# A change to a kernel

A Trainium2 kernel in raw Bass. Each change is traced through the code before it is run; then its result is given, and at the end why.

## The inputs

From the reference program:

~~~python
kernel_name = 'mk_seq_postln_d1_jaxref_r8_38e36b'
~~~

The reference program's inputs, by name, type and shape:

~~~text
L0_attn_x: float32 [32, 256, 128]
L0_attn_in_proj_w: float32 [512, 128]
L0_attn_in_proj_b: float32 [512]
L0_attn_conv_w: float32 [256, 1, 4]
L0_attn_conv_b: float32 [256]
L0_attn_A_log: float32 [256, 16]
L0_attn_B_param: float32 [256, 16]
L0_attn_C_param: float32 [256, 16]
L0_attn_log_dt: float32 [256]
L0_attn_out_proj_w: float32 [128, 256]
L0_attn_out_proj_b: float32 [128]
L0_ffn_shared_w1: float32 [256, 128]
L0_ffn_shared_w2: float32 [128, 256]
L0_ffn_expert_w1: float32 [8, 256, 128]
L0_ffn_expert_w2: float32 [8, 128, 256]
L0_ffn_router_w: float32 [8, 128]
L0_ffn_ln_gamma: float32 [128]
L0_ffn_ln_beta: float32 [128]
~~~

## The kernel

This version passes the check below. Parts that the changes do not touch are left out, as marked.

~~~python
from contextlib import ExitStack
import concourse.bass as bass
from concourse import mybir
F32 = mybir.dt.float32
I32 = mybir.dt.int32
ALU = mybir.AluOpType
ACT = mybir.ActivationFunctionType
AX = mybir.AxisListType
P = 128
BATCH, SEQ, DM = 32, 256, 128
TOK = BATCH * SEQ
DI = 256
NH = DI // P
NST = 16
L = 32
CH = SEQ // L
NC = BATCH * CH
NI = 32
TAPS = 4
BLK = 512
NBLK = TOK // BLK
BB = BLK // SEQ
CB = BLK // L
TB = BLK // P
NT = TOK // P
NE = 8
FF = 256
FH = FF // P
ROW = DM + 1
# ... lines 30 to 43 stand in the diff
        def sem(name):
            return ctx.enter_context(nc.semaphore(name))
        bank = [ctx.enter_context(nc.psum_tensor(f"bank{n}", [P, 512], F32)) for n in range(8)]
        u_reg = sb("u_reg", [P, NH * NI * NC])
# ... lines 48 to 54 stand in the diff
        leave = o_reg[:, :].rearrange("p (h i m) -> p h i m", h=NH, i=NI)
        z_rows = t_reg[:, :].rearrange("p (t w) -> p t w", w=ROW)
        hT = o_reg[:, :].rearrange("p (k n) -> p k n", n=BLK)
        xn = e_reg[:, :].rearrange("p (t d) -> p t d", d=DM)
# ... lines 59 to 61 left out
        acc = [[work[:, 3100 + 512 * (2 * r + h):3100 + 512 * (2 * r + h + 1)] for h in range(NH)]
               for r in range(3)]
# ... lines 64 to 72 stand in the diff
        small = sb("small", [P, 16 + 64 + 64])
        in_b_sb = small[:, 0:4]
# ... lines 75 to 80 left out
        gam = small[:, 112:113]
        bet = small[:, 113:114]
        tap_bias = small[:, 114:116]
        outb = sb("outb", [P, DM])
        ident = sb("ident", [P, P])
        decay = sb("decay", [P, NI])
        first_mask = sb("first_mask", [P, BATCH, CH])
        stats = [sb(f"stats{r}", [P, TB, 6]) for r in range(2)]
        mv = [sb(f"mv{r}", [P, TB, 2]) for r in range(2)]
        rs = [sb(f"rs{r}", [P, 6, TB]) for r in range(2)]
        half_neg = sb("half_neg", [P, TB])
        logits = sb("logits", [P, NE, NT])
        top_p = sb("top_p", [P, NT])
        slot = sb("slot", [P, NT], I32)
        tile_expert = sb("tile_expert", [P, SLOT_TILES], I32)
        sc = u_reg
# ... lines 97 to 104 left out
        pw_f = sc[:, 1280:2304].rearrange("p (h n t) -> p h n t", h=NH, n=NST)
        pw = sc[:, 256:2304]
# ... lines 107 to 118 stand in the diff
        w1T = u_reg[:, 2 * GW:3 * GW]
        w2T = u_reg[:, 3 * GW:4 * GW]
# ... lines 121 to 124 left out
        hs12 = u_reg[:, v0 + 32:v0 + 59]
# ... lines 126 to 155 stand in the diff
        def _(sp):
# ... lines 157 to 160 left out
            for k in range(NBLK):
                if k >= 2:
                    sp.wait_ge(S["a_mm"], k - 1)
                sp.dma_start(xT_sb[k % 2], xT[:, k * BLK:(k + 1) * BLK]).then_inc(S[f"xT_in{k % 2}"], 16)
            for k in range(NBLK):
                if k < 2:
                    sp.wait_ge(S["a_mm"], NBLK - 1 + k)
                else:
# ... lines 169 to 175 stand in the diff
            sp.dma_start(n1[:, 0, :, :], sw1.rearrange("(h p) d -> p h d", p=P)).then_inc(S["w_in"], 16)
            for e in range(NE):
                sp.dma_start(n1[:, 1 + e, :, :], ew1[e].rearrange("(h p) d -> p h d", p=P)).then_inc(S["w_in"], 16)
# ... lines 179 to 206 stand in the diff
            pe.wait_ge(S["params_in"], 16 * NPAR)
# ... lines 208 to 250 left out
            def x2(k):
                pe.wait_ge(S[f"cT_in{k % 2}"], 16 * (k // 2 + 1))
                if k:
                    pe.wait_ge(S["c_gate"], NH * k)
                else:
                    pe.wait_ge(S["b_evac"], 2 * NI)
                for h in range(NH):
                    last = mm(bank[h][:, :], w_in[:, DI + h * P:DI + (h + 1) * P], xT_sb[k % 2], start=True, stop=True)
                last.then_inc(S["c_x2"], 1)
            def project(k):
                pe.wait_ge(S["c_mul"], NH * (k + 1))
                if k >= 2:
# ... lines 263 to 269 stand in the diff
                pe.wait_ge(S["c_z"], TB * (k + 1))
                if k >= 2:
                    pe.wait_ge(S["c_hT"], k - 1)
                for j in range(TB):
                    last = nc.tensor.transpose(bank[4 + k % 2][:, j * P:(j + 1) * P], z_rows[:, TB * k + j, 0:DM],
                                               ident[:, :])
                last.then_inc(S["c_zt"], 1)
            def route(k):
                pe.wait_ge(S["c_hT"], k + 1)
                if k:
                    pe.wait_ge(S["c_lg"], k)
                for j in range(TB):
                    last = mm(bank[6][:, NE * j:NE * (j + 1)], hT[:, k, j * P:(j + 1) * P], w_rt[:, :],
# ... lines 283 to 299 stand in the diff
            for g in range(9):
# ... lines 301 to 332 left out
            pe.wait_ge(S["r_dve"], R_LAST)
# ... lines 334 to 386 stand in the diff
            act.wait_ge(S["params_in"], 16 * NPAR)
            af(dt_, logdt, ACT.Exp).then_inc(S["tb_act"], 1)
# ... lines 389 to 402 stand in the diff
                    act.wait_ge(S["a_conv"], 6 * (k - 1))
                if k >= 3:
                    act.wait_ge(S["a_tr"], NH * (k - 2))
                for h in range(NH):
                    ps = bank[2 * (k % 2) + h][:, :]
                    af(x1p[k % 2][h][:, :, TAPS - 1:], ps.rearrange("p (b t) -> p b t", b=BB), ACT.Identity,
                       bias=in_b_sb[:, h:h + 1]).then_inc(S["a_evac"], 1)
                    af(acc[k % 3][h], ps, ACT.Identity, bias=tap_bias[:, h:h + 1],
                       scale=conv_w_sb[:, h, TAPS - 1:TAPS]).then_inc(S["a_evac"], 1)
# ... lines 412 to 417 stand in the diff
                act.wait_ge(S["a_conv"], 6 * (k + 1))
# ... lines 419 to 428 left out
            def gates(k):
                act.wait_ge(S["c_x2"], k + 1)
                if k >= 2:
                    act.wait_ge(S["c_mul"], NH * (k - 1))
                elif k == 0:
                    act.wait_ge(S["b_y"], NI)
                    act.wait_ge(S["fill_in"], 16 * (SLOT_TILES // FILL + 1))
                for h in range(NH):
                    af(gate[k % 2][h], bank[h][:, :], ACT.Silu, bias=in_b_sb[:, 2 + h:3 + h]).then_inc(S["c_gate"], 1)
# ... lines 438 to 449 stand in the diff
                act.wait_ge(S["w_t"], g + 1)
                both = u_reg[:, 2 * GW:4 * GW]
                af(both[:, 512 * g:512 * (g + 1)], bank[2 + g % 2][:, :], ACT.Copy).then_inc(S["w_c"], 1)
            for k in range(NBLK):
# ... lines 454 to 456 left out
                for h in range(FH):
                    af(h1[k % 2][h], bank[2 * (k % 2) + h][:, :], ACT.Silu).then_inc(S["s_act"], 1)
            def known(v):
# ... lines 460 to 483 stand in the diff
            n_tb = [0]
            def table(ins):
                ins.then_inc(S["tb_dve"], 1)
# ... lines 487 to 492 stand in the diff
            dtb = dt_.rearrange("p (h a) -> p h a", a=1).broadcast_to([P, NH, NST])
            table(v.tensor_tensor(a_, aexp, dtb, ALU.mult))
# ... lines 495 to 505 left out
            table(v.tensor_tensor(flat(pw_f), wide(a_), times(t_fwd), ALU.mult))
            dve.wait_ge(S["tb_act"], 3)
# ... lines 508 to 514 stand in the diff
            table(v.tensor_copy(dsrc.rearrange("p (h n) -> p h n", h=NH), pw_f[:, :, :, L - 1]))
            settled()
            for h in range(NH):
                table(v.tensor_reduce(kpad[:, h, 0:L], ksrc[:, h, :, :].rearrange("p n t -> p t n"), AX.X, ALU.add))
                table(v.transpose(etr[:, h, :, :].rearrange("p n i -> p (n i)"), esrc[:, h, :, :].rearrange("p n t -> p (n t)")))
                table(v.transpose(otr[:, h, :, :].rearrange("p t i -> p (t i)"), osrc[:, h, :, :].rearrange("p t s -> p (t s)")))
# ... lines 521 to 533 stand in the diff
                    v.tensor_copy(enter[rows, h, :, 32 * q + 16 * h:32 * q + 16 * h + 16],
                                  etr[rows, h, :, :].rearrange("p n i -> p i n")).then_inc(S["tb_place_dve"], 1)
# ... lines 536 to 545 left out
            def spread(k):
                dve.wait_ge(S["a_silu"], NH * (k + 1))
# ... lines 548 to 554 stand in the diff
            conv(0)
# ... lines 556 to 571 left out
            def gather(k):
# ... lines 573 to 590 stand in the diff
                if k >= 2:
                    dve.wait_ge(S["c_rs"], k - 1)
# ... lines 593 to 595 left out
            def normalise(k):
                dve.wait_ge(S["c_rs"], k + 1)
# ... lines 598 to 627 stand in the diff
            cnt = rsm[:, 128:136]
# ... lines 629 to 631 left out
            base = rsm[:, 160:168]
            w8 = rsm[:, 168:176]
# ... lines 634 to 639 stand in the diff
                return ap.rearrange("p (e a) -> p e a", a=1).broadcast_to([P, NE, NT])
# ... lines 641 to 667 left out
            r_step(v.tensor_tensor(rt[4], rt[4], over_t(base), ALU.add))
# ... lines 669 to 674 stand in the diff
            r_step(v.tensor_reduce(ef, ej, AX.X, ALU.add))
# ... lines 676 to 699 left out
            for k in range(NBLK):
                dve.wait_ge(S["s_dn"], k + 1)
                xv = xn[:, TB * k:TB * (k + 1), :]
                v.tensor_tensor(xv, bank[4 + k % 2][:, :].rearrange("p (j d) -> p j d", j=TB), xv,
# ... lines 704 to 757 stand in the diff
            g.dma_start(outb[:, :], out_b.rearrange("(a d) -> a d", a=1).broadcast_to([P, DM])).then_inc(S["fill_in"], 16)
            g.memset(work[:, 1024:3096], 0.0).then_inc(S["consts"], 1)
            g.iota(t_rev, pattern=[[-1, L]], base=L - 1, channel_multiplier=0,
                   allow_small_or_imprecise_dtypes=True).then_inc(S["consts"], 1)
            g.iota(t_fwd, pattern=[[1, L]], base=1, channel_multiplier=0,
                   allow_small_or_imprecise_dtypes=True).then_inc(S["consts"], 1)
            g.memset(ident[:, :], 0.0).then_inc(S["consts"], 1)
            g.memset(first_mask[:, :, :], 1.0).then_inc(S["consts"], 1)
            g.memset(half_neg[:, :], -0.5).then_inc(S["consts"], 1)
            pool.wait_ge(S["consts"], 6)
# ... lines 768 to 777 stand in the diff
                    rows = slice(32 * q, 32 * q + 32)
                    g.tensor_copy(leave[rows, h, :, 32 * q:32 * q + 32],
                                  otr[rows, h, :, :].rearrange("p t i -> p i t")).then_inc(S["tb_place_pool"], 1)
            def multipliers(i, r, peel):
                if not peel:
                    pool.wait_ge(S["b_h"], i - 1)
                g.tensor_tensor(decay_row[r], first_mask[:, :, :].rearrange("p b c -> p (b c)"),
# ... lines 785 to 789 left out
            with pool.Fori(1, NI // 2) as j:
# ... lines 791 to 802 stand in the diff
            def multiply(k):
# ... lines 804 to 812 stand in the diff
            pool_chain = sem("pool_chain")
            def chain(ins):
                ins.then_inc(pool_chain, 1)
                n_p[0] += 1
                pool.wait_ge(pool_chain, n_p[0])
            def rstd(k):
# ... lines 819 to 823 left out
                chain(g.tensor_tensor(t[:, 1, :], t[:, 0, :], half_neg[:, :], ALU.pow))
# ... lines 825 to 836 stand in the diff
                rstd(k)
            pool.wait_ge(S["c_z"], TB * NBLK)
# ... lines 839 to 854 stand in the diff
            def scatter(j, r):
                pool.wait_ge(S["d_y"], j + 1)
                g.indirect_dma_start(routed_out, bass.IndirectOffsetOnAxis(ap=zt[r][:, DM:ROW].bitcast(I32), axis=0),
                                     yt[r], None).then_inc(S[f"d_sc{r}"], 16)
            for j in range(SLOT_TILES):
                scatter(j, j % 4)
            for k in range(NBLK):
                pool.wait_ge(S["e_ag"], TB * (k + 1))
                if k >= 2:
# ... lines 864 to 872 stand in the diff
    from concourse.bass_utils import run_bass_kernel_spmd as run
    a = {k: np.asarray(v) for k, v in inputs.items()}
    rows = np.ascontiguousarray(a["L0_attn_x"].reshape(TOK, DM))
# ... lines 876 to 894 left out
~~~

## The check

Each version is built for the chip and then run in the instruction-level simulator with its race detector on. The run must end, and the outputs must be finite and agree with the reference within bounds. A version can fail by a data race, a semaphore race, a deadlock, NaN or inf, wrong values, a read of memory that it has not written, or a refusal by the build. The simulator fills memory that was never written with NaN and refuses most reads of bytes that still belong to an earlier tile. The race detector takes semaphore waits and drains, with what follows from them, as order. Queue order serves between TensorE's matmuls and transposes, except in the row-tile case below; on another engine it does not order a compute instruction's write after an earlier compute instruction's read, whatever the distance. It also counts as data races, when nothing orders them, two engines on one PSUM bank and 32-partition quadrant, reads included; two matmuls from different row tiles of one tiling mode into one bank and quadrant; and two Pool instructions in which different Q7 cores both read or both write the same 16 partitions, the cores being counted from each operand's start partition. A wait on an engine's compute instruction covers its earlier compute instructions. Most reads of SBUF or PSUM bytes last written under another tensor's name are refused, padding included.

## Change 1, to the kernel above

~~~diff
--- before.py
+++ after.py
@@ -30,14 +30,16 @@
 SLOT_TILES = NT + NE
 PADW = SEQ + TAPS - 1
 EPS = 1e-5
+GRP = 8
 FILL = SLOT_TILES // 3
 def build(nc, xT, x, in_wT, in_b, conv_w, conv_b, a_log, b_par, c_par, log_dt, out_wT, out_b,
           sw1, sw2, ew1, ew2, routerT, gamma, beta, out):
     sorted_rows = nc.dram_tensor("sorted_rows", (SLOT_TILES * P, ROW), F32).ap()
     routed_out = nc.dram_tensor("routed_out", (TOK + SLOT_TILES * P, DM), F32).ap()
-    x_tiles = x.rearrange("(k j p) d -> k p j d", j=TB, p=P)
-    out_tiles = out.rearrange("(k j p) d -> k p j d", j=TB, p=P)
-    routed_tiles = routed_out[0:TOK, :].rearrange("(k j p) d -> k p j d", j=TB, p=P)
+    x_tiles = x.rearrange("(k p j) d -> k p j d", j=TB, p=P)
+    out_tiles = out.rearrange("(k p j) d -> k p j d", j=TB, p=P)
+    routed_tiles = routed_out[0:TOK, :].rearrange("(k p j) d -> k p j d", j=TB, p=P)
+    sorted_slots = sorted_rows.rearrange("(p j) w -> p j w", p=P)
     with ExitStack() as ctx:
         def sb(name, shape, dt=F32):
             return ctx.enter_context(nc.sbuf_tensor(name, shape, dt))
@@ -48,7 +50,7 @@
         t_reg = sb("t_reg", [P, NT * ROW])
         e_reg = sb("e_reg", [P, NH * NI * P])
         o_reg = sb("o_reg", [P, NH * NI * P])
-        work = sb("work", [P, 6272])
+        work = sb("work", [P, 7168])
         u_all = u_reg[:, :].rearrange("p (h i c) -> p h i c", h=NH, i=NI)
         toep = t_reg[:, 0:NH * NI * P].rearrange("p (h i m) -> p h i m", h=NH, i=NI)
         enter = e_reg[:, :].rearrange("p (h i m) -> p h i m", h=NH, i=NI)
@@ -64,9 +66,10 @@
         decay_row = [work[:, 1024 + 256 * r:1280 + 256 * r] for r in range(2)]
         states = [work[:, 1536 + 256 * r:1792 + 256 * r] for r in range(2)]
         gate = [[work[:, 1024 + 512 * (2 * r + h):1536 + 512 * (2 * r + h)] for h in range(NH)] for r in range(2)]
-        yT = [[work[:, 3072 + 512 * (2 * r + h):3584 + 512 * (2 * r + h)] for h in range(NH)] for r in range(2)]
-        x_in = [sb(f"x_in{r}", [P, TB, DM]) for r in range(2)]
-        res = [work[:, 5120 + 512 * r:5632 + 512 * r].rearrange("p (j d) -> p j d", j=TB) for r in range(2)]
+        yT = [[work[:, 3072 + 512 * (2 * r + h):3584 + 512 * (2 * r + h)] for h in range(NH)] for r in range(3)]
+        late = sb("late", [P, 2048])
+        x_in = [late[:, 512 * r:512 * r + 512].rearrange("p (j d) -> p j d", j=TB) for r in range(2)]
+        res = [work[:, 6144 + 512 * r:6656 + 512 * r].rearrange("p (j d) -> p j d", j=TB) for r in range(2)]
         w_in = sb("w_in", [P, 2 * DI])
         w_out = sb("w_out", [P, NH, DM])
         w_rt = sb("w_rt", [P, NE])
@@ -107,12 +110,12 @@
         esrc = sc[:, 2304:3328].rearrange("p (h n t) -> p h n t", h=NH, n=NST)
         ksrc = sc[:, 3328:4352].rearrange("p (h n t) -> p h n t", h=NH, n=NST)
         kpad = sc[:, 4352:4480].rearrange("p (h t) -> p h t", h=NH)
+        windows = [bass.AP(sc[:, :].tensor, 4352 + 64 * h, [[NH * NI * NC, P], [1, L], [1, L]]) for h in range(NH)]
         osrc = sc[:, 4480:6528].rearrange("p (h t s) -> p h t s", h=NH, s=32)
         dsrc = sc[:, 6528:6560]
         ttr = sc[:, 6592:8640].rearrange("p (h t i) -> p h t i", h=NH, i=NI)
         etr = sc[:, 8640:9664].rearrange("p (h n i) -> p h n i", h=NH, i=NI)
-        otr = sc[:, 9664:11712].rearrange("p (h t i) -> p h t i", h=NH, i=NI)
-        tsrc = sc[:, 11712:13760].rearrange("p (h t s) -> p h t s", h=NH, s=32)
+        otr = late[:, :].rearrange("p (h t i) -> p h t i", h=NH, i=NI)
         GW = (1 + NE) * FF
         nat1 = u_reg[:, 0:GW]
         nat2 = u_reg[:, GW:2 * GW]
@@ -126,30 +129,31 @@
         nhs12 = u_reg[:, v0 + 64:v0 + 91]
         s12 = u_reg[:, v0:v0 + 27]
         rt = [work[:, 512 * n:512 * (n + 1)].rearrange("p (e t) -> p e t", e=NE) for n in range(6)]
-        rsm = sb("rsm", [P, 640])
+        rsm = work[:, 4736:5376]
         lead_mask = work[:, 3072:3584].rearrange("p (e t) -> p e t", e=NE)
         tri = work[:, 3584:3712]
         ones = work[:, 3712:3840]
         h1 = [[u_reg[:, v0 + 128 + 512 * (2 * r + h):v0 + 640 + 512 * (2 * r + h)] for h in range(FH)] for r in range(2)]
-        zt = [sb(f"zt{r}", [P, ROW]) for r in range(4)]
-        hb = [work[:, 128 * r:128 * r + 128] for r in range(2)]
-        ab = [work[:, 256 + 256 * r:512 + 256 * r] for r in range(2)]
-        aT = [work[:, 768 + 256 * r:1024 + 256 * r] for r in range(2)]
-        yt = [work[:, 1280 + 128 * r:1408 + 128 * r] for r in range(4)]
-        yb = [work[:, 2048 + 512 * r:2560 + 512 * r].rearrange("p (j d) -> p j d", j=TB) for r in range(2)]
-        ob = [work[:, 3072 + 512 * r:3584 + 512 * r].rearrange("p (j d) -> p j d", j=TB) for r in range(2)]
+        zt = [z_rows[:, m, :] for m in range(GRP)]
+        ids = sb("ids", [P, GRP], I32)
+        hb = [work[:, 128 * r:128 * r + 128] for r in range(4)]
+        w1s = [work[:, 512 + 256 * r:768 + 256 * r] for r in range(4)]
+        ab = [work[:, 1536 + 256 * r:1792 + 256 * r] for r in range(4)]
+        yt = [work[:, 2560 + 128 * r:2688 + 128 * r] for r in range(GRP)]
+        yb = [work[:, 3584 + 512 * r:4096 + 512 * r].rearrange("p (j d) -> p j d", j=TB) for r in range(4)]
+        ob = [work[:, 5632 + 512 * r:6144 + 512 * r].rearrange("p (j d) -> p j d", j=TB) for r in range(3)]
         fill = work[:, 2048:2048 + FILL * ROW].rearrange("p (j w) -> p j w", w=ROW)
         S = {n: sem(n) for n in (
-            "params_in", "consts", "tb_act", "tb_dve", "tb_zero", "tb_place_act", "tb_place_dve", "tb_place_pool",
+            "params_in", "consts", "tb_act", "tb_dve", "tb_zero", "tb_zero_dve", "tb_place_act", "tb_place_dve", "tb_place_pool",
             "xT_in0", "xT_in1", "a_mm", "a_evac", "a_conv", "a_silu", "a_tr",
             "b_s", "b_y", "b_h", "b_d0", "b_evac",
             "x_in0s", "x_in1s", "cT_in0", "cT_in1", "c_x2", "c_gate", "c_ytr", "c_mul", "c_xb", "c_out", "c_r",
             "c_st", "c_ag", "c_rs", "c_xn", "c_z", "c_zt", "c_hT", "c_l", "c_lg",
             "r_dve", "r_exp", "r_pe", "r_cst", "fill_in", "unused", "scat",
             "w_in", "w_q", "w_t", "w_c", "s_up", "s_act", "s_dn", "s_add",
-            "d_in0", "d_in1", "d_in2", "d_in3", "d_t", "d_h", "d_up", "d_act", "d_t2", "d_at", "d_o", "d_y",
-            "d_sc0", "d_sc1", "d_sc2", "d_sc3",
-            "e_in0", "e_in1", "e_y", "e_st", "e_ag", "e_rs", "e_n", "e_out0", "e_out1")}
+            "d_in0", "d_in1", "d_t", "d_h", "d_w", "d_id", "d_up", "d_act", "d_o", "d_y",
+            *(f"d_sc{m}" for m in range(8)), "e_in0", "e_in1", "e_in2", "e_in3", "e_y", "e_st", "e_ag", "e_rs", "e_n",
+            "e_out0", "e_out1", "e_out2")}
         NPAR = 12
         block = ctx.enter_context(nc.Block())
         @block.sync
@@ -169,7 +173,7 @@
                     sp.wait_ge(S["c_x2"], k - 1)
                     sp.wait_ge(S["c_r"], k - 1)
                 sp.dma_start(xT_sb[k % 2], xT[:, k * BLK:(k + 1) * BLK]).then_inc(S[f"cT_in{k % 2}"], 16)
-                sp.dma_start(x_in[k % 2][:, :, :], x_tiles[k]).then_inc(S[f"x_in{k % 2}s"], 16)
+                sp.dma_start(x_in[k % 2], x_tiles[k]).then_inc(S[f"x_in{k % 2}s"], 16)
             sp.wait_ge(S["c_ytr"], NH * NBLK)
             n1 = nat1.rearrange("p (e h d) -> p e h d", h=FH, d=DM)
             n2 = nat2.rearrange("p (e f) -> p e f", f=FF)
@@ -179,28 +183,30 @@
             sp.dma_start(n2[:, 0, :], sw2).then_inc(S["w_in"], 16)
             sp.dma_start(n2[:, 1:, :], ew2.rearrange("e d f -> d e f")).then_inc(S["w_in"], 16)
             sp.wait_ge(S["scat"], 16 * NT)
-            def load(j, q, r):
+            def load(q, half):
                 if not (isinstance(q, int) and q == 0):
-                    sp.wait_ge(S[f"d_sc{r}"], 16 * q)
-                sp.dma_start(zt[r][:, :], sorted_rows[bass.ds(j * P, P), :]).then_inc(S[f"d_in{r}"], 16)
-            for r in range(4):
-                load(r, 0, r)
-            with sp.Fori(1, SLOT_TILES // 4) as q:
-                for r in range(4):
-                    load(q * 4 + r, q, r)
-            for r in range(4):
-                sp.wait_ge(S[f"d_sc{r}"], 16 * (SLOT_TILES // 4))
-            for k in range(NBLK + 1):
+                    sp.wait_ge(S["d_t"], q * GRP - 4 + 4 * half)
+                    sp.wait_ge(S["d_id"], q * 2 - 1 + half)
+                sp.dma_start(z_rows[:, 4 * half:4 * half + 4, :],
+                             sorted_slots[:, bass.ds(q * GRP + 4 * half, 4), :]).then_inc(S[f"d_in{half}"], 16)
+            load(0, 0)
+            load(0, 1)
+            with sp.Fori(1, SLOT_TILES // GRP) as q:
+                load(q, 0)
+                load(q, 1)
+            for m in range(GRP):
+                sp.wait_ge(S[f"d_sc{m}"], 16 * (SLOT_TILES // GRP))
+            for k in range(NBLK + 3):
                 if k < NBLK:
-                    if k >= 2:
-                        sp.wait_ge(S["e_n"], TB * (k - 1))
-                    sp.dma_start(yb[k % 2], routed_tiles[k]).then_inc(S[f"e_in{k % 2}"], 16)
-                if k >= 1:
-                    m = k - 1
+                    if k >= 4:
+                        sp.wait_ge(S["e_n"], TB * (k - 3))
+                    sp.dma_start(yb[k % 4], routed_tiles[k]).then_inc(S[f"e_in{k % 4}"], 16)
+                if k >= 3:
+                    m = k - 3
                     sp.wait_ge(S["e_n"], TB * (m + 1))
-                    sp.dma_start(out_tiles[m], ob[m % 2]).then_inc(S[f"e_out{m % 2}"], 16)
-            for r in range(2):
-                sp.wait_ge(S[f"e_out{r}"], 16 * (NBLK // 2))
+                    sp.dma_start(out_tiles[m], ob[m % 3]).then_inc(S[f"e_out{m % 3}"], 16)
+            for r in range(3):
+                sp.wait_ge(S[f"e_out{r}"], 16 * ((NBLK + 2 - r) // 3))
         @block.tensor
         def _(pe):
             mm = nc.tensor.matmul
@@ -263,7 +269,7 @@
                     pe.wait_ge(S["c_r"], k - 1)
                 for j in range(TB):
                     for h in range(NH):
-                        last = mm(bank[2 + k % 2][:, j * P:(j + 1) * P], yT[k % 2][h][:, j * P:(j + 1) * P],
+                        last = mm(bank[2 + k % 2][:, j * P:(j + 1) * P], yT[k % 3][h].rearrange("p (m j) -> p j m", j=TB)[:, j, :],
                                   w_out[:, h, :], start=(h == 0), stop=(h == NH - 1))
                 last.then_inc(S["c_out"], 1)
             def turn_z(k):
@@ -283,17 +289,18 @@
                               start=True, stop=True)
                 last.then_inc(S["c_l"], 1)
             x2(0)
-            for k in range(NBLK + 2):
-                if k + 1 < NBLK:
-                    x2(k + 1)
+            x2(1)
+            for k in range(NBLK + 3):
                 if k < NBLK:
                     project(k)
-                if 1 <= k <= NBLK:
-                    turn_z(k - 1)
-                if k >= 2:
-                    route(k - 2)
+                if k + 2 < NBLK:
+                    x2(k + 2)
+                if 2 <= k < NBLK + 2:
+                    turn_z(k - 2)
+                if k >= 3:
+                    route(k - 3)
             pe.wait_ge(S["r_dve"], 9)
-            pe.wait_ge(S["r_cst"], 5)
+            pe.wait_ge(S["r_cst"], 6)
             mm(bank[7][:, :], tri, rt[1].rearrange("p e t -> p (e t)"), start=True, stop=True)
             mm(bank[5][:, :], ones, rt[1].rearrange("p e t -> p (e t)"), start=True, stop=True).then_inc(S["r_pe"], 1)
             tv = tern[:, :]
@@ -334,53 +341,43 @@
             def known(v):
                 return isinstance(v, int)
             def turn(j, q, r):
-                pe.wait_ge(S[f"d_in{r}"], (q + 1) * 16)
+                pe.wait_ge(S[f"d_in{r // 4}"], (q + 1) * 16)
                 if not (known(j) and j < 2):
                     pe.wait_ge(S["d_h"], j - 1)
                 nc.tensor.transpose(bank[r % 2][:, 0:P], zt[r][:, 0:DM], ident[:, :]).then_inc(S["d_t"], 1)
             def expert_up(j, r):
-                e = pe.value_load(tile_expert[0:1, bass.ds(j, 1)], min_val=0, max_val=NE - 1)
                 pe.wait_ge(S["d_h"], j + 1)
+                pe.wait_ge(S["d_w"], j + 1)
                 if not (known(j) and j < 2):
                     pe.wait_ge(S["d_act"], j - 1)
-                mm(bank[2 + r % 2][:, 0:FF], hb[r % 2], w1T[:, bass.ds(e * FF + FF, FF)],
-                   start=True, stop=True).then_inc(S["d_up"], 1)
-            def turn_hidden(j, r):
-                pe.wait_ge(S["d_act"], j + 1)
-                if not (known(j) and j < 2):
-                    pe.wait_ge(S["d_at"], j - 1)
                 for h in range(FH):
-                    last = nc.tensor.transpose(bank[4 + r % 2][:, h * P:(h + 1) * P], ab[r % 2][:, h * P:(h + 1) * P],
-                                               ident[:, :])
-                last.then_inc(S["d_t2"], 1)
+                    last = mm(bank[2 + r % 2][:, h * P:(h + 1) * P], w1s[r % 4][:, h * P:(h + 1) * P], hb[r % 4],
+                              start=True, stop=True)
+                last.then_inc(S["d_up"], 1)
             def expert_down(j, r):
                 e = pe.value_load(tile_expert[0:1, bass.ds(j, 1)], min_val=0, max_val=NE - 1)
-                pe.wait_ge(S["d_at"], j + 1)
+                pe.wait_ge(S["d_act"], j + 1)
                 if not (known(j) and j < 2):
                     pe.wait_ge(S["d_y"], j - 1)
                 for h in range(FH):
-                    last = mm(bank[6 + r % 2][:, 0:DM], aT[r % 2][:, h * P:(h + 1) * P],
+                    last = mm(bank[4 + r % 2][:, 0:DM], ab[r % 4][:, h * P:(h + 1) * P],
                               w2T[:, bass.ds(e * FF + (FF + h * P), DM)], start=(h == 0), stop=(h == FH - 1))
                 last.then_inc(S["d_o"], 1)
             def pe_steps(j0, q, first=False):
-                for r in range(4):
+                for r in range(GRP):
                     turn(j0 + r, q, r)
-                    if not first or r >= 1:
-                        expert_up(j0 + r - 1, (r - 1) % 4)
                     if not first or r >= 2:
-                        turn_hidden(j0 + r - 2, (r - 2) % 4)
-                    if not first or r >= 3:
-                        expert_down(j0 + r - 3, (r - 3) % 4)
+                        expert_up(j0 + (r - 2), (r - 2) % GRP)
+                    if not first or r >= 4:
+                        expert_down(j0 + (r - 4), (r - 4) % GRP)
             pe_steps(0, 0, first=True)
-            with pe.Fori(1, SLOT_TILES // 4) as q:
-                pe_steps(q * 4, q)
+            with pe.Fori(1, SLOT_TILES // GRP) as q:
+                pe_steps(q * GRP, q)
             n = SLOT_TILES
-            expert_up(n - 1, 3)
-            turn_hidden(n - 2, 2)
-            expert_down(n - 3, 1)
-            turn_hidden(n - 1, 3)
-            expert_down(n - 2, 2)
-            expert_down(n - 1, 3)
+            for m in range(4):
+                if m < 2:
+                    expert_up(n - 2 + m, GRP - 2 + m)
+                expert_down(n - 4 + m, GRP - 4 + m)
         @block.scalar
         def _(act):
             af = nc.scalar.activation
@@ -389,14 +386,6 @@
             af(aexp, alog, ACT.Exp).then_inc(S["tb_act"], 1)
             act.wait_ge(S["tb_dve"], 6)
             af(pw, pw, ACT.Exp).then_inc(S["tb_act"], 1)
-            act.wait_ge(S["tb_zero"], 6)
-            act.wait_ge(S["tb_dve"], TB_TR)
-            for h in range(NH):
-                for q in range(4):
-                    rows = slice(32 * q, 32 * q + 32)
-                    af(toep[rows, h, :, 32 * q:32 * q + 32],
-                       ttr[rows, h, :, :].rearrange("p t i -> p i t")[:, :, ::-1],
-                       ACT.Copy).then_inc(S["tb_place_act"], 1)
             def evac(k):
                 act.wait_ge(S["a_mm"], k + 1)
                 if k >= 2:
@@ -412,6 +401,14 @@
             act.wait_ge(S["consts"], 8)
             act.wait_ge(S["tb_dve"], 7)
             evac(0)
+            act.wait_ge(S["tb_zero_dve"], 1)
+            act.wait_ge(S["tb_dve"], TB_TR)
+            for h in range(NH):
+                for q in range(4):
+                    rows = slice(32 * q, 32 * q + 32)
+                    af(toep[rows, h, :, 32 * q:32 * q + 32],
+                       ttr[rows, h, :, :].rearrange("p t i -> p i t")[:, :, ::-1],
+                       ACT.Copy).then_inc(S["tb_place_act"], 1)
             for k in range(NBLK):
                 if k + 1 < NBLK:
                     evac(k + 1)
@@ -438,12 +435,22 @@
             def norm_T(k):
                 act.wait_ge(S["c_zt"], k + 1)
                 af(hT[:, k, :], bank[4 + k % 2][:, :], ACT.Identity, bias=bet, scale=gam).then_inc(S["c_hT"], 1)
+            def ffn_norm(k):
+                act.wait_ge(S["c_xn"], TB * (k + 1))
+                if k == 0:
+                    act.wait_ge(S["r_cst"], 1)
+                for j in range(TB):
+                    af(z_rows[:, TB * k + j, 0:DM], xn[:, TB * k + j, :], ACT.Copy,
+                       scale=rs[k % 2][:, 4, j:j + 1]).then_inc(S["c_z"], 1)
             gates(0)
-            for k in range(NBLK + 1):
-                if k + 1 < NBLK:
-                    gates(k + 1)
-                if k >= 1:
-                    norm_T(k - 1)
+            gates(1)
+            for k in range(NBLK + 2):
+                if 1 <= k <= NBLK:
+                    ffn_norm(k - 1)
+                if k + 2 < NBLK:
+                    gates(k + 2)
+                if 2 <= k:
+                    norm_T(k - 2)
             act.wait_ge(S["r_dve"], 2)
             af(rt[0], rt[0], ACT.Exp).then_inc(S["r_exp"], 1)
             for g in range(9):
@@ -460,24 +467,32 @@
                 return isinstance(v, int)
             def d_norm(j, r):
                 act.wait_ge(S["d_t"], j + 1)
-                if not (known(j) and j < 2):
-                    act.wait_ge(S["d_up"], j - 1)
-                af(hb[r % 2], bank[r % 2][:, 0:P], ACT.Identity, bias=bet, scale=gam).then_inc(S["d_h"], 1)
+                if not (known(j) and j < 4):
+                    act.wait_ge(S["d_up"], j - 3)
+                af(hb[r % 4], bank[r % 2][:, 0:P], ACT.Identity, bias=bet, scale=gam).then_inc(S["d_h"], 1)
             def d_silu(j, r):
                 act.wait_ge(S["d_up"], j + 1)
-                if not (known(j) and j < 2):
-                    act.wait_ge(S["d_t2"], j - 1)
-                af(ab[r % 2], bank[2 + r % 2][:, 0:FF], ACT.Silu).then_inc(S["d_act"], 1)
+                if not (known(j) and j < 4):
+                    act.wait_ge(S["d_o"], j - 3)
+                af(ab[r % 4], bank[2 + r % 2][:, 0:FF], ACT.Silu).then_inc(S["d_act"], 1)
+            def act_steps(j0, first=False):
+                for r in range(GRP):
+                    d_norm(j0 + r, r)
+                    if not first or r >= 2:
+                        d_silu(j0 + (r - 2), (r - 2) % GRP)
             act.wait_ge(S["r_dve"], R_LAST)
-            for r in range(4):
-                d_norm(r, r)
-                if r:
-                    d_silu(r - 1, r - 1)
-            with act.Fori(1, SLOT_TILES // 4) as q:
-                for r in range(4):
-                    d_norm(q * 4 + r, r)
-                    d_silu(q * 4 + (r - 1), (r - 1) % 4)
-            d_silu(SLOT_TILES - 1, 3)
+            act_steps(0, first=True)
+            with act.Fori(1, SLOT_TILES // GRP) as q:
+                act_steps(q * GRP)
+            d_silu(SLOT_TILES - 2, GRP - 2)
+            d_silu(SLOT_TILES - 1, GRP - 1)
+            for k in range(NBLK):
+                act.wait_ge(S["e_rs"], k + 1)
+                if k >= 3:
+                    act.wait_ge(S[f"e_out{k % 3}"], 16 * (k // 3))
+                for j in range(TB):
+                    af(ob[k % 3][:, j, :], yb[k % 4][:, j, :], ACT.Identity, bias=rs[k % 2][:, 3, j:j + 1],
+                       scale=rs[k % 2][:, 1, j:j + 1]).then_inc(S["e_n"], 1)
         @block.vector
         def _(dve):
             v = nc.vector
@@ -487,6 +502,8 @@
                 n_tb[0] += 1
             def settled():
                 dve.wait_ge(S["tb_dve"], n_tb[0])
+            v.memset(toep, 0.0).then_inc(S["tb_zero_dve"], 1)
+            v.memset(enter, 0.0).then_inc(S["tb_zero_dve"], 1)
             dve.wait_ge(S["params_in"], 16 * NPAR)
             table(v.tensor_tensor(tap_bias, in_b_sb[:, 0:NH], conv_w_sb[:, :, TAPS - 1], ALU.mult))
             dve.wait_ge(S["tb_act"], 2)
@@ -508,7 +525,7 @@
             table(v.tensor_tensor(tap_bias, tap_bias, conv_b_sb, ALU.add))
             table(v.tensor_tensor(flat(esrc), flat(pw_r), wide(db), ALU.mult))
             table(v.tensor_tensor(flat(ksrc), flat(pw_r), wide(wk), ALU.mult))
-            dve.wait_ge(S["tb_zero"], 6)
+            dve.wait_ge(S["tb_zero"], 2)
             for h in range(NH):
                 table(v.tensor_tensor(osrc[:, h, :, 16 * h:16 * h + 16], pw_f[:, h, :, :].rearrange("p n t -> p t n"),
                                       cpar[:, h, :].rearrange("p (a n) -> p a n", a=1).broadcast_to([P, L, NST]), ALU.mult))
@@ -521,13 +538,10 @@
             table(v.transpose(decay[:, :], dsrc))
             settled()
             for h in range(NH):
-                for t in range(L):
-                    table(v.tensor_copy(tsrc[:, h, t, :], kpad[:, h, t:t + L]))
-            settled()
-            for h in range(NH):
-                table(v.transpose(ttr[:, h, :, :].rearrange("p t i -> p (t i)"), tsrc[:, h, :, :].rearrange("p t s -> p (t s)")))
+                table(v.transpose(ttr[:, h, :, :], windows[h]))
             assert n_tb[0] == TB_TR, n_tb[0]
             settled()
+            dve.wait_ge(S["tb_zero_dve"], 2)
             for h in range(NH):
                 for q in range(4):
                     rows = slice(32 * q, 32 * q + 32)
@@ -548,7 +562,6 @@
                 if k == 0:
                     dve.wait_ge(S["tb_place_dve"], 8)
                     dve.wait_ge(S["tb_place_act"], 8)
-                    dve.wait_ge(S["tb_place_pool"], 8)
                 for h in range(NH):
                     v.transpose(u_all[:, h, :, CB * k:CB * (k + 1)].rearrange("p i c -> p c i"),
                                 acc[k % 3][h].rearrange("p (c t) -> p c t", t=L)).then_inc(S["a_tr"], 1)
@@ -573,18 +586,18 @@
                 if k == 0:
                     dve.wait_ge(S["b_evac"], 2 * NI)
                     dve.wait_ge(S["fill_in"], 16 * (SLOT_TILES // FILL + 1))
-                if k >= 2:
-                    dve.wait_ge(S["c_out"], k - 1)
-                for h in range(NH):
-                    v.transpose(yT[k % 2][h].rearrange("p (c t) -> p c t", t=L),
+                if k >= 3:
+                    dve.wait_ge(S["c_out"], k - 2)
+                for h in range(NH):
+                    v.transpose(yT[k % 3][h].rearrange("p (c t) -> p c t", t=L),
                                 u_all[:, h, :, CB * k:CB * (k + 1)].rearrange("p i c -> p c i")).then_inc(S["c_ytr"], 1)
             def residual(k):
                 dve.wait_ge(S["c_out"], k + 1)
                 dve.wait_ge(S["c_xb"], k + 1)
                 if k >= 2:
-                    dve.wait_ge(S["c_z"], TB * (k - 1))
+                    dve.wait_ge(S["c_xn"], TB * (k - 1))
                 v.tensor_tensor(res[k % 2], bank[2 + k % 2][:, :].rearrange("p (j d) -> p j d", j=TB),
-                                x_in[k % 2][:, :, :], ALU.add).then_inc(S["c_r"], 1)
+                                x_in[k % 2], ALU.add).then_inc(S["c_r"], 1)
                 dve.wait_ge(S["c_r"], k + 1)
                 for j in range(TB):
                     v.bn_stats(stats[k % 2][:, j, :], res[k % 2][:, j, :]).then_inc(S["c_st"], 1)
@@ -598,30 +611,28 @@
                 for j in range(TB):
                     v.tensor_scalar(xn[:, TB * k + j, :], res[k % 2][:, j, :], mv[k % 2][:, j, 0:1],
                                     rs[k % 2][:, 1, j:j + 1], ALU.subtract, ALU.mult).then_inc(S["c_xn"], 1)
-                for j in range(TB):
-                    v.tensor_scalar(z_rows[:, TB * k + j, 0:DM], res[k % 2][:, j, :], mv[k % 2][:, j, 0:1],
-                                    rs[k % 2][:, 5, j:j + 1], ALU.subtract, ALU.mult).then_inc(S["c_z"], 1)
             def keep_logits(k):
                 dve.wait_ge(S["c_l"], k + 1)
                 v.tensor_copy(logits[:, :, TB * k:TB * (k + 1)].rearrange("p e j -> p j e"),
                               bank[6][:, 0:TB * NE].rearrange("p (j e) -> p j e", e=NE)).then_inc(S["c_lg"], 1)
             gather(0)
-            for k in range(NBLK + 3):
+            gather(1)
+            for k in range(NBLK + 4):
+                if k + 2 < NBLK:
+                    gather(k + 2)
                 if k < NBLK:
                     residual(k)
-                if k + 1 < NBLK:
-                    gather(k + 1)
                 if 1 <= k <= NBLK:
                     normalise(k - 1)
-                if k >= 3:
-                    keep_logits(k - 3)
+                if k >= 4:
+                    keep_logits(k - 4)
             n_r = [0]
             def r_step(ins):
                 ins.then_inc(S["r_dve"], 1)
                 n_r[0] += 1
                 dve.wait_ge(S["r_dve"], n_r[0])
             dve.wait_ge(S["c_lg"], NBLK)
-            dve.wait_ge(S["r_cst"], 5)
+            dve.wait_ge(S["r_cst"], 6)
             dve.wait_ge(S["c_out"], NBLK)
             mx = rsm[:, 0:64]
             best = rsm[:, 64:128]
@@ -634,6 +645,8 @@
             one8 = rsm[:, 176:184]
             sumexp = rsm[:, 192:256]
             posf = rsm[:, 256:320]
+            slot_lo = rsm[:, 480:544].bitcast(I32)
+            slot_hi = rsm[:, 544:608].bitcast(I32)
             jf = rsm[:, 320:320 + SLOT_TILES]
             ef = rsm[:, 400:400 + SLOT_TILES]
             def over_t(ap):
@@ -669,6 +682,12 @@
             r_step(v.tensor_tensor(rt[4], rt[4], rt[1], ALU.mult))
             r_step(v.tensor_reduce(posf, by_t(rt[4]), AX.X, ALU.add))
             r_step(v.tensor_copy(slot[:, :], posf))
+            r_step(v.tensor_scalar(slot_lo, slot[:, :], P - 1, None, ALU.bitwise_and))
+            r_step(v.tensor_scalar(slot_hi, slot[:, :], 7, None, ALU.arith_shift_right))
+            r_step(v.tensor_copy(posf, slot_lo))
+            r_step(v.tensor_copy(sumexp, slot_hi))
+            r_step(v.scalar_tensor_tensor(out=slot[:, :], in0=posf, scalar=float(SLOT_TILES), in1=sumexp,
+                                          op0=ALU.mult, op1=ALU.add))
             ej = work[:, 4096:4096 + SLOT_TILES * NE].rearrange("p (j e) -> p j e", e=NE)
             r_step(v.tensor_tensor(ej, jf.rearrange("p (j a) -> p j a", a=1).broadcast_to([P, SLOT_TILES, NE]),
                                    upto.rearrange("p (a e) -> p a e", a=1).broadcast_to([P, SLOT_TILES, NE]), ALU.is_ge))
@@ -704,54 +723,51 @@
                                 ALU.add).then_inc(S["s_add"], 1)
             def known(x_):
                 return isinstance(x_, int)
-            def d_hidden(j, r):
-                dve.wait_ge(S["d_t2"], j + 1)
-                if not (known(j) and j < 2):
-                    dve.wait_ge(S["d_o"], j - 1)
-                v.tensor_copy(aT[r % 2], bank[4 + r % 2][:, 0:FF]).then_inc(S["d_at"], 1)
+            def fetch(j, q, r):
+                e = dve.value_load(tile_expert[0:1, bass.ds(j, 1)], min_val=0, max_val=NE - 1)
+                if not (known(j) and j < 4):
+                    dve.wait_ge(S["d_up"], j - 3)
+                v.tensor_copy(w1s[r % 4], w1T[:, bass.ds(e * FF + FF, FF)]).then_inc(S["d_w"], 1)
+                if r % 4 == 0:
+                    dve.wait_ge(S[f"d_in{r // 4}"], (q + 1) * 16)
+                    if not (known(q) and q == 0):
+                        dve.wait_ge(S[f"d_sc{r + 3}"], q * 16)
+                    v.tensor_copy(ids[:, r:r + 4], z_rows[:, r:r + 4, DM:ROW].bitcast(I32)
+                                  .rearrange("p t a -> p (t a)")).then_inc(S["d_id"], 1)
             def d_rows(j, q, r):
                 dve.wait_ge(S["d_o"], j + 1)
                 if not (known(q) and q == 0):
                     dve.wait_ge(S[f"d_sc{r}"], q * 16)
-                v.tensor_copy(yt[r], bank[6 + r % 2][:, 0:DM]).then_inc(S["d_y"], 1)
-            def dve_steps(j0, q, last=False):
-                for r in range(4):
-                    if not last or r < 3:
-                        d_hidden(j0 + (r + 1), (r + 1) % 4)
-                    d_rows(j0 + r, q, r)
-            d_hidden(0, 0)
-            dve_steps(0, 0)
-            with dve.Fori(1, SLOT_TILES // 4 - 1) as q:
-                dve_steps(q * 4, q)
-            dve_steps(SLOT_TILES - 4, SLOT_TILES // 4 - 1, last=True)
-            dve.wait_ge(S["d_y"], SLOT_TILES)
+                v.tensor_copy(yt[r], bank[4 + r % 2][:, 0:DM]).then_inc(S["d_y"], 1)
+            def dve_steps(j0, q, first=False):
+                for r in range(GRP):
+                    fetch(j0 + r, q, r)
+                    if r >= 4:
+                        d_rows(j0 + (r - 4), q, r - 4)
+                    elif not first:
+                        d_rows(j0 + (r - 4), q - 1, r + 4)
+            dve_steps(0, 0, first=True)
+            dve_steps(GRP, 1)
+            with dve.Fori(2, SLOT_TILES // GRP) as q:
+                dve_steps(q * GRP, q)
+            for m in range(4):
+                d_rows(SLOT_TILES - 4 + m, SLOT_TILES // GRP - 1, 4 + m)
             def e_sum(k):
-                dve.wait_ge(S[f"e_in{k % 2}"], 16 * (k // 2 + 1))
-                for j in range(TB):
-                    v.scalar_tensor_tensor(out=yb[k % 2][:, j, :], in0=yb[k % 2][:, j, :],
+                dve.wait_ge(S[f"e_in{k % 4}"], 16 * (k // 4 + 1))
+                for j in range(TB):
+                    v.scalar_tensor_tensor(out=yb[k % 4][:, j, :], in0=yb[k % 4][:, j, :],
                                            scalar=top_p[:, TB * k + j:TB * k + j + 1], in1=xn[:, TB * k + j, :],
                                            op0=ALU.mult, op1=ALU.add).then_inc(S["e_y"], 1)
+                if k >= 2:
+                    dve.wait_ge(S["e_rs"], k - 1)
                 for j in range(TB):
                     dve.wait_ge(S["e_y"], TB * k + j + 1)
-                    v.bn_stats(stats[k % 2][:, j, :], yb[k % 2][:, j, :]).then_inc(S["e_st"], 1)
-                if k >= 2:
-                    dve.wait_ge(S["e_rs"], k - 1)
-                    dve.wait_ge(S["e_n"], TB * (k - 1))
+                    v.bn_stats(stats[k % 2][:, j, :], yb[k % 4][:, j, :]).then_inc(S["e_st"], 1)
                 for j in range(TB):
                     dve.wait_ge(S["e_st"], TB * k + j + 1)
                     v.bn_aggr(mv[k % 2][:, j, :], stats[k % 2][:, j, :]).then_inc(S["e_ag"], 1)
-            def e_norm(k):
-                dve.wait_ge(S["e_rs"], k + 1)
-                if k >= 2:
-                    dve.wait_ge(S[f"e_out{k % 2}"], 16 * (k // 2))
-                for j in range(TB):
-                    v.tensor_scalar(ob[k % 2][:, j, :], yb[k % 2][:, j, :], mv[k % 2][:, j, 0:1],
-                                    rs[k % 2][:, 1, j:j + 1], ALU.subtract, ALU.mult).then_inc(S["e_n"], 1)
-            e_sum(0)
-            for k in range(NBLK):
-                if k + 1 < NBLK:
-                    e_sum(k + 1)
-                e_norm(k)
+            for k in range(NBLK):
+                e_sum(k)
         @block.gpsimd
         def _(pool):
             g = nc.gpsimd
@@ -768,10 +784,9 @@
             g.memset(first_mask[:, :, 0:1], 0.0).then_inc(S["consts"], 1)
             g.affine_select(out=ident[:, :], in_=ident[:, :], compare_op=ALU.not_equal, fill=1.0, base=0,
                             pattern=[[-1, P]], channel_multiplier=1).then_inc(S["consts"], 1)
-            for ap in (kpad, osrc, toep, enter, leave):
+            for ap in (kpad, osrc, leave):
                 g.memset(ap, 0.0).then_inc(S["tb_zero"], 1)
-            g.memset(rsm[:, 176:184], 1.0).then_inc(S["tb_zero"], 1)
-            pool.wait_ge(S["tb_zero"], 6)
+            pool.wait_ge(S["tb_zero"], 3)
             pool.wait_ge(S["tb_dve"], TB_TR)
             for h in range(NH):
                 for q in range(4):
@@ -791,12 +806,12 @@
                 multipliers(j * 2, 0, False)
                 multipliers(j * 2 + 1, 1, False)
             g.memset(work[:, 2048:2048 + FILL * ROW], 0.0).then_inc(S["unused"], 1)
-            sorted_fill = sorted_rows.rearrange("(n j p) w -> n p j w", j=FILL, p=P)
+            sorted_fill = sorted_rows.rearrange("(p n j) w -> n p j w", j=FILL, p=P)
             for n in range(SLOT_TILES // FILL):
                 pool.wait_ge(S["unused"], n + 1)
                 pool.wait_ge(S["fill_in"], 16 * (n + 1))
-                g.iota(fill[:, :, DM:ROW].bitcast(I32).rearrange("p j a -> p (j a)"), pattern=[[P, FILL]],
-                       base=TOK + n * FILL * P, channel_multiplier=1).then_inc(S["unused"], 1)
+                g.iota(fill[:, :, DM:ROW].bitcast(I32).rearrange("p j a -> p (j a)"), pattern=[[1, FILL]],
+                       base=TOK + n * FILL, channel_multiplier=SLOT_TILES).then_inc(S["unused"], 1)
                 pool.wait_ge(S["unused"], n + 2)
                 g.dma_start(sorted_fill[n], fill).then_inc(S["fill_in"], 16)
             pool.wait_ge(S["fill_in"], 16 * (SLOT_TILES // FILL + 1))
@@ -804,9 +819,9 @@
                 pool.wait_ge(S["c_gate"], NH * (k + 1))
                 pool.wait_ge(S["c_ytr"], NH * (k + 1))
                 for h in range(NH):
-                    g.tensor_tensor(yT[k % 2][h], yT[k % 2][h], gate[k % 2][h], ALU.mult).then_inc(S["c_mul"], 1)
+                    g.tensor_tensor(yT[k % 3][h], yT[k % 3][h], gate[k % 2][h], ALU.mult).then_inc(S["c_mul"], 1)
                 pool.wait_ge(S[f"x_in{k % 2}s"], 16 * (k // 2 + 1))
-                g.tensor_tensor(x_in[k % 2][:, :, :], x_in[k % 2][:, :, :],
+                g.tensor_tensor(x_in[k % 2], x_in[k % 2],
                                 outb[:, :].rearrange("p (a d) -> p a d", a=1).broadcast_to([P, TB, DM]),
                                 ALU.add).then_inc(S["c_xb"], 1)
             n_p = [0]
@@ -825,12 +840,11 @@
                 chain(g.tensor_tensor(t[:, 2, :], t[:, 1, :], t[:, 1, :], ALU.mult))
                 chain(g.tensor_tensor(t[:, 3, :], t[:, 2, :], var, ALU.mult))
                 chain(g.tensor_scalar(t[:, 3, :], t[:, 3, :], EPS, None, ALU.add))
-                chain(g.tensor_tensor(t[:, 4, :], t[:, 3, :], half_neg[:, :], ALU.pow))
-                g.tensor_tensor(t[:, 5, :], t[:, 4, :], t[:, 1, :], ALU.mult).then_inc(S["c_rs"], 1)
+                g.tensor_tensor(t[:, 4, :], t[:, 3, :], half_neg[:, :], ALU.pow).then_inc(S["c_rs"], 1)
             pool.wait_ge(S["tb_place_pool"], 8)
             multiply(0)
-            g.iota(z_rows[:, :, DM:ROW].bitcast(I32).rearrange("p t a -> p (t a)"), pattern=[[P, NT]], base=0,
-                   channel_multiplier=1).then_inc(S["r_cst"], 1)
+            g.iota(z_rows[:, :, DM:ROW].bitcast(I32).rearrange("p t a -> p (t a)"), pattern=[[BLK, NBLK], [1, TB]], base=0,
+                   channel_multiplier=TB).then_inc(S["r_cst"], 1)
             for k in range(NBLK):
                 if k + 1 < NBLK:
                     multiply(k + 1)
@@ -839,16 +853,17 @@
             pool.wait_ge(S["c_out"], NBLK)
             g.memset(lead_mask, 1.0).then_inc(S["r_cst"], 1)
             g.memset(work[:, 3584:3840], 1.0).then_inc(S["r_cst"], 1)
+            g.memset(rsm[:, 176:184], 1.0).then_inc(S["r_cst"], 1)
             g.iota(rsm[:, 168:176], pattern=[[-1, NE]], base=NE, channel_multiplier=0,
                    allow_small_or_imprecise_dtypes=True)
             g.iota(rsm[:, 320:320 + SLOT_TILES], pattern=[[1, SLOT_TILES]], base=0, channel_multiplier=0,
                    allow_small_or_imprecise_dtypes=True)
-            pool.wait_ge(S["r_cst"], 3)
+            pool.wait_ge(S["r_cst"], 4)
             g.memset(lead_mask[:, :, 0:1], 0.0).then_inc(S["r_cst"], 1)
             g.affine_select(out=tri, in_=tri, compare_op=ALU.is_gt, fill=0.0, base=0,
                             pattern=[[1, P]], channel_multiplier=-1).then_inc(S["r_cst"], 1)
             pool.wait_ge(S["fill_in"], 16 * (SLOT_TILES // FILL + 1))
-            pool.wait_ge(S["r_dve"], 24)
+            pool.wait_ge(S["r_dve"], 29)
             for t in range(NT):
                 g.indirect_dma_start(sorted_rows, bass.IndirectOffsetOnAxis(ap=slot[:, t:t + 1], axis=0),
                                      z_rows[:, t, :], None).then_inc(S["scat"], 16)
@@ -864,9 +879,12 @@
                     pool.wait_ge(S["e_n"], TB * (k - 1))
                 t = rs[k % 2]
                 chain(g.tensor_scalar(t[:, 0, :], mv[k % 2][:, :, 1], EPS, None, ALU.add))
-                g.tensor_tensor(t[:, 1, :], t[:, 0, :], half_neg[:, :], ALU.pow).then_inc(S["e_rs"], 1)
-TB_TR = 85
-R_LAST = 28
+                g.tensor_scalar(t[:, 2, :], mv[k % 2][:, :, 0], -1.0, None, ALU.mult).then_inc(pool_chain, 1)
+                n_p[0] += 1
+                chain(g.tensor_tensor(t[:, 1, :], t[:, 0, :], half_neg[:, :], ALU.pow))
+                g.tensor_tensor(t[:, 3, :], t[:, 2, :], t[:, 1, :], ALU.mult).then_inc(S["e_rs"], 1)
+TB_TR = 21
+R_LAST = 33
 def kernel(**inputs):
     import numpy as np
     import concourse.bacc as bacc
~~~

### Trace

1. The hunks, in order.
   - Token tiles become `(k p j)`. `sorted_slots` is `(p j)`, with SLOT_TILES = 72.
   - `work` grows from 6272 to 7168 floats. `yT` gets three slots, `late` (2048 floats) carries `x_in` and `otr`, and `res` moves.
   - `windows` replaces `tsrc`. `rsm` moves into `work`.
   - `zt` becomes rows of `z_rows`, and `ids` is new. The `ab`, `yt`, `yb`, `ob` slots move, `hb` grows to four slots and `w1s` is new. Semaphores `d_sc0..7` and `e_in0..3` appear.
   - SP: routed loads in halves of four, `yb` mod 4, `ob` mod 3.
   - PE: strided `yT`, new skew, routed banks 0-5. ACT: `toep` placement later, `ffn_norm`, final norm.
   - DVE: memsets of `toep` and `enter`, window transposes, the pool wait in `spread` removed, slot arithmetic, `fetch`, `d_rows`.
   - Pool: fewer memsets, new fill and ids, constants, `rstd` without row 5, final bias. TB_TR = 21, R_LAST = 33.

2. Layout. Output row m of `project` for j takes column 4m+j, so it is token 512k+4m+j, matching `x_tiles`. The iota gives 512k + j + 4p, the same token. The old slot number s = 128·tile + p becomes (s & 127)·72 + (s >> 7), at most 127·72+71 = 9215. `sorted_slots` reads row 72p + j. These agree. The fill pattern gives TOK + 24n + j + 72p, which is distinct for every slot.

3. Table counts. The 64 removed copies turn 85 into 21. `windows[h]` reads 4352+64h+t+s with t+s at most 62, inside the 64 floats of `kpad[:, h]`. The row stride NH*NI*NC = 16384 is one row of `u_reg`. The upper half of `kpad` is zeroed by Pool's first `tb_zero`, and DVE waits for 2. Five added `r_step` calls turn 24 into 29 and 28 into 33. `r_cst` runs: ids 1, lead 2, ones 3, `rsm` ones 4, lead column 5, tri 6; the waits at 4 and 6 match.

4. Space. The printed tensors are: `u_reg` 65536, `t_reg` 33024, `e_reg` and `o_reg` 65536, `work` 28672, `late` 8192, `small` 576, weights 3104, `outb` and `ident` 1024, `decay` 128, `first_mask` 1024, `stats`, `mv`, `rs` and `half_neg` 464, `logits` 2048, `top_p`, `slot`, `tile_expert` and `ids` 832. The sum is 210160 bytes. The Trainium skill's SBUF page leaves about 208 KiB after the scratch. The printed part fits; any allocation in the omitted lines 59 to 61, 75 to 80, 97 to 104 and 121 to 124 cannot be added.

5. `otr` in `late`. Pool reads it in `g.tensor_copy(leave[...], otr[...])`, incrementing `tb_place_pool`. SP writes `x_in[0]`, which is `late[:, 0:512]`, after `sp.wait_ge(S["a_mm"], NBLK - 1 + k)`, so at 15. Does a_mm 15 follow Pool's copies? The removed `dve.wait_ge(S["tb_place_pool"], 8)` stood in `spread(0)`, and `a_tr` feeds `evac` at k >= 3, so it formerly carried that order. The printed phase A chain now runs through `a_evac`, `a_conv`, `a_silu` and `a_tr`, with only `tb_place_dve` and `tb_place_act`. The visible Pool wait on `tb_place_pool` holds Pool alone. PE lines 208 to 250 are left out, so an order there is not excluded; in print this pair is unordered. It counts as a probable race.

6. Phase C. `gather(3)` waits `c_out` 1 before reusing `yT[0]`, and `gates(2)` waits `c_mul` 2 before reusing `gate[0]`. `residual(2)` waits `c_xn` 4, since only `xn` still reads `res`. `ffn_norm` reads `xn` scaled by `rs` row 4, that is 1/sqrt(r²·var+eps), which equals the old row 5 on the unscaled value. `x2(2)` comes after `project(0)`, which needs `c_mul` 2, available from gates(0). No cycle appears.

7. Routed loads. `load(1, 0)` waits `d_t` ≥ 8−4+0 = 4 and `d_id` ≥ 2−1+0 = 1, then overwrites `z_rows[:, 0:4, :]` including column DM. That is sufficient for the PE transposes of rows 0-3 and for the copy into `ids[:, 0:4]`. Who else reads rows 0-3? The scatter is outside every hunk: old lines 855 to 863 lie between the hunks at 839-854 and 864. It still reads
   `IndirectOffsetOnAxis(ap=zt[r][:, DM:ROW].bitcast(I32), axis=0)` and is called as `scatter(j, j % 4)`.
   `zt[m]` is now `z_rows[:, m, :]`, so scatter 0 takes offsets from the very bytes `load(1, 0)` rewrites. `ids` is written and never read.

8. Is scatter 0 ordered before `load(1, 0)`? Scatter 0 starts after `d_y` 1. DVE issues d_rows(0) in the r=4 step, after `fetch(0)`, which raised `d_id` to 1. `d_t` 4 needs `d_h` 2 and input only, not `d_y`. Neither SP wait covers a scatter; the earlier load waited on `d_sc{r}` and that wait is gone. Nothing in the other direction orders them either. The DMA write and the offset read are therefore unordered, for rows 0 to 3. The same holds for the later loads of rows 0 to 3: scatter 4 to 7 also use zt[0..3].

9. Follow further. Scatter increments only `d_sc0` to `d_sc3`, because r = j % 4. DVE at q = 1, r = 0 waits `d_sc3` ≥ 16, met by scatter 3. At q = 1, r = 4, `fetch(12, 1, 4)` waits `d_sc7` ≥ 16, and no instruction increments `d_sc7`. DVE stops there, with d_rows(7) done. SP's last waits on `d_sc4..7` could not pass either. Scatter 4 would also send `yt[0]` instead of `yt[4]`. So even without a race report the run cannot end.

10. Which comes first? `load(1, 0)` is released in the first group, soon after four transposes and the first id copy. Scatter 0 is released by `d_rows(0)`, still in group 0. Both precede DVE's stop in group 1 at r = 4. The conflicting accesses are both made before the hang.

11. The tail. `yb` reuse at k = 4 waits `e_n` 4. `ob[0]` reuse at k = 3 waits `e_out0` 16. Final e_out counts are (18−r)//3 = 6, 5, 5 for 16 blocks. The bias is −mean·rstd from rows 2 and 1, ordered by the chain. These close.

12. Ranking. The unordered overwrite of the scatter offsets is certain in the printed code and occurs before the missing `d_sc7` increment; the `late` pair would be earlier still. The hang is certain if no race is reported first. The forecast is a data race, with deadlock as the main alternative.

Verdict before the run: it fails with a data race (chance of passing: 2 in 100).

### Result

The version failed with a data race.

~~~text
RaceCondition: Single-core race (core 0)
WRITE(late) without proper synchronization with prior op READ(late) which is Pool instruction #18, but this WRITE is only synchronized with Pool instructions through #16. The current op is SDMA packets on HWDGE queue of SP (qSPDynamicHW) engines 0,1,2,3,4,5,6,7,8,9,10,11,12,13,14,15 (#29 on engine 0).
Prior Instruction I-4462 :  PL TensorCopy wait:S[tb_dve]>=21 out=[dt.float32@o_reg_set:[[8192, 32], [128, 32], [1, 32]]] in=[dt.float32@late_set:[[2048, 32], [1, 32], [32, 32]]]  update:S[tb_place_pool]++1
Current Instruction I-96 :  SP DMACopy out=[dt.float32@late_set:[[2048, 128], [1, 512]]] in=[dt.float32@x_set:[[512, 128], [1, 512]]] queue=qSPDynamicHW mode=Copy oob_is_err=True cce_op=AluOpType.bypass single_packet=False ant_dge_precooked=True  update:S[x_in0s]+=16
~~~

## Trying a fix

Step 5 found this fault: SP's I-96 writes `late` after Pool's `otr` read I-4462, Pool instruction #18, while the write is synchronized only through #16. SP must wait for `tb_place_pool` 8. Steps 7 to 9 name the remaining slip: scatter must take `ids` and slots modulo `GRP`.

~~~diff
--- before.py
+++ after.py
@@ -170,4 +170,5 @@
                 if k < 2:
                     sp.wait_ge(S["a_mm"], NBLK - 1 + k)
+                    sp.wait_ge(S["tb_place_pool"], 8)
                 else:
                     sp.wait_ge(S["c_x2"], k - 1)
@@ -870,8 +871,8 @@
             def scatter(j, r):
                 pool.wait_ge(S["d_y"], j + 1)
-                g.indirect_dma_start(routed_out, bass.IndirectOffsetOnAxis(ap=zt[r][:, DM:ROW].bitcast(I32), axis=0),
+                g.indirect_dma_start(routed_out, bass.IndirectOffsetOnAxis(ap=ids[:, r:r + 1], axis=0),
                                      yt[r], None).then_inc(S[f"d_sc{r}"], 16)
             for j in range(SLOT_TILES):
-                scatter(j, j % 4)
+                scatter(j, j % GRP)
             for k in range(NBLK):
                 pool.wait_ge(S["e_ag"], TB * (k + 1))
~~~

All eight Pool copies now precede both first `x_in` loads, and those copies need nothing from the waiting loads. Scatter uses `ids`, which a reload of `z_rows` does not touch. Eight semaphores each receive nine increments of 16, matching SP's final 144. The wait on `d_sc7` at group 1 follows `d_rows(7)`, so no cycle appears. The main risk is an order that rests on left-out lines, or the reuse of `ids` behind one scatter semaphore. Chance of passing: 77 in 100.

The patched version failed with a data race.

~~~text
RaceCondition: Serialization hazard (Pool instruction with Q7 core 0 reading SBUF partitions 32-47 then Pool instruction with Q7 core 2 reading SBUF partitions 32-47): the earlier instruction is Pool instruction #23 and engine Pool is only synchronized with Pool instructions through #17 when the current instruction issues; two Q7 cores both reading, or both writing, the same 16 SBUF partitions at the same time can corrupt data and hang the Pool engine (seen on trn2 hardware). Make the Pool engine wait for the earlier instruction's completion before it issues the current one.
Earlier instruction:
I-4469 :  PL TensorCopy out=[dt.float32@o_reg_set+266272:[[8192, 32], [128, 32], [1, 32]]] in=[dt.float32@late_set+66560:[[2048, 32], [1, 32], [32, 32]]]  update:S[tb_place_pool]++1
Current instruction:
[cut]
~~~

### A second try, on top of the first

The first fault is gone and another one that it hid now shows. Input offset 66560 is 32·2048 + 1024: partition 32, h = 1, q = 1, the sixth placement copy, so Pool #23 when the first is #18. Counted from that start partition, Q7 core 0 reads partitions 32-47. A later Pool instruction from partition 0 reads them with core 2. It is cut from the message; likely it is the first `g.tensor_tensor(decay_row[r], first_mask...)`. Pool is synchronized only through #17. The change removed the `tb_place_pool` wait in `spread(0)`, which likely ordered these copies through DVE; Pool's printed wait stands only before `multiply(0)`. SP's new wait does not reach Pool. Pool needs its own wait for all eight copies directly after the loop, which covers whichever instruction follows. The loop is the only printed Pool code that starts at other partitions.

~~~diff
--- before.py
+++ after.py
@@ -795,4 +795,5 @@
                     g.tensor_copy(leave[rows, h, :, 32 * q:32 * q + 32],
                                   otr[rows, h, :, :].rearrange("p t i -> p i t")).then_inc(S["tb_place_pool"], 1)
+            pool.wait_ge(S["tb_place_pool"], 8)
             def multipliers(i, r, peel):
                 if not peel:
~~~

The wait finishes all eight copies before any later Pool instruction issues, so cores 0 and 2 cannot both read partitions 32-47 at one time. The count is 2·4 = 8, raised only by earlier Pool instructions, so no deadlock can arise. Pool's later signals carry the finished `leave` to consumers that follow them. SP's wait remains needed. The scatter repair has not yet been reached by a run, and an order in left-out lines may still fail. Chance of passing: 77 in 100.

The patched version passed the check.

The pass bears out both waits together and lets the scatter hunk stand; no run tested that hunk alone, and the patched version was not run on a chip. The patch cures both reported faults. It keeps `late` and the new `spread`, and gives up the overlap of Pool's placement copies with its next instructions. That the first `decay_row` multiply was the other instruction, and that the removed wait had ordered it through DVE, were guesses at left-out lines.

## Why change 1 failed

The message gives the first rule: a write needs an order after every earlier read of the same bytes. In the passing kernel `x_in` was a tensor of its own and `otr` lay in `sc`, so that pair did not exist.

The check gives the second: two Pool instructions must not let different Q7 cores both read, or both write, the same 16 partitions unordered. Copies that start at partition 32, 64 or 96 must therefore be ordered before a Pool instruction that starts at partition 0 and also reads their partitions. Likely the wait removed from `spread` had supplied it, through left-out lines.

The hazards are real on a chip: the Trainium skill's architecture overview says engines run in parallel and order only through semaphores. If Pool ran late, token rows would enter `leave`. SP's wait for `a_mm` 15 puts most of phase A's blocks before the load, so a chip may seldom show it; this was not run. The second pair stands in Pool's own queue, and its message reports corrupt data or a hung Pool engine on trn2 hardware.

The trace in hindsight. The headline was a different cause: step 12 ranked the scatter offsets first. Step 5 had found the reported pair but called it only "a probable race", because PE lines are left out; the result settles that no order existed. Step 5 also saw the removed `tb_place_pool` wait, but asked only about SP's write and missed the Q7 core pair among Pool's own instructions. The build settles step 4's open space doubt.

Step 8 is false: "`d_t` 4 needs `d_h` 2 and input only". `expert_up(0)` stands before `turn(3)` in `pe_steps`, so `d_w` 1 is needed too. `d_y` is still absent from that chain.

Steps 7 to 9 name further faults that no run reported. Both patches already carried their repair, so the pass of the patched version agrees with those steps but does not prove them.

To carry over. When two buffers are merged into one tensor, list the last access to the old contents on each engine and find an order, by a wait or a drain or by what follows from them, from that access to the first write of the new contents. Check in the same diff whether a removed wait carried that order, and whether it also kept apart Pool instructions that start at different partitions.
